# Decoder layer with self-attention, cross-attention and a routed mixture-of-experts feed-forward

A Trainium2 kernel in raw Bass, and a series of changes to it. Each change is traced through the code, then its result is given.

The kernel runs `B + 2` software-pipelined slots: slot `n` does self-attention for row `n`, cross-attention for row `n - 1`, and the second normalisation and router logits for row `n - 2`. The tensor engine writes matmuls and transposes into eight PSUM banks, the scalar and vector engines read them back, and the gpsimd engine prepares split operands. In slots `B` and `B + 1`, which have no self-attention, the table `FILL` inserts the first `NFILL` gate and up products of the experts: `gate_up(i)` on the tensor engine, `gate(i)` on the scalar engine and `hidden(i)` on the vector engine. `gu_bank(i)` picks the bank of each product. Every order between engines comes from counting semaphores such as `gated`, `silued` and `hid_done`.

## The inputs

The reference program's inputs, by name, type and shape:

~~~text
x: float32 [8, 128, 128]
ctx_1024: float32 [8, 128, 128]
mask_BxSxS2_ik1: int32 [8, 128, 128]
L0_attn_w_q: float32 [16, 64, 128]
L0_attn_w_k: float32 [16, 64, 128]
L0_attn_w_v: float32 [16, 64, 128]
L0_attn_w_o: float32 [128, 1024]
L0_xattn_Wq: float32 [128, 128]
L0_xattn_bq: float32 [128]
L0_xattn_Wk: float32 [128, 128]
L0_xattn_bk: float32 [128]
L0_xattn_Wv: float32 [128, 128]
L0_xattn_bv: float32 [128]
L0_xattn_Wo: float32 [128, 128]
L0_xattn_bo: float32 [128]
L0_ffn_router_w: float32 [8, 128]
L0_ffn_w_gate: float32 [8, 256, 128]
L0_ffn_w_up: float32 [8, 256, 128]
L0_ffn_w_down: float32 [8, 128, 256]
~~~

## The kernel

This version passes the check below. Parts that the changes do not touch are left out, as marked.

~~~python
from contextlib import ExitStack
import concourse.bass as bass
from concourse import mybir
F32 = mybir.dt.float32
F32R = mybir.dt.float32r
BF16 = mybir.dt.bfloat16
I32 = mybir.dt.int32
ALU = mybir.AluOpType
ACT = mybir.ActivationFunctionType
AX_X = mybir.AxisListType.X
P = 128
EPS = 1e-5
NEG = -1e30
JITTER2 = 0.02
def head_order(H):
    return [[8 * (g // 2) + g % 2 + 2 * i for i in range(4)] for g in range(H // 4)]
def spread(ap, axis, count):
    wide = ap.unsqueeze(axis)
    shape = list(wide.shape)
    shape[axis] = count
    return wide.broadcast_to(shape)
def build_decoder(nc, x, xT, ctxT, mask, wqT, wkT, wvT, woT, cwqT, cwkT, cwvT, cwoT, cbq, cbk, cbv, cbo,
                  parts, routerT, gateT, upT, down, out):
    B, S, D = x.shape
    H, DQ = 16, 64
    HC, DC = 16, 8
    E = routerT.shape[1]
    F = gateT.shape[1] // E
    NG = H // 4
    FB = F // P
    KB = E * FB
    CH = 256
    NCH = B * S // CH
    TB = CH // P
    WP = E * F // B
    GROUPS = head_order(H)
    ORDER = [("s", 0), ("s", 1), ("s", 2), ("c", 0), ("s", 3), ("c", 1), ("c", 2), ("c", 3)]
    CROSS_ONLY = [("c", j) for j in range(4)]
    AT_X2, AT_LOGITS, AT_CAT, AT_OUT = 1, 2, (3, 6), 7
    AT_K_FIRST = (0, 2)
    AT_X2_LAST, AT_LOGITS_LAST = 0, 0
    FILL = {(B, "start"): [0, 1], (B, "ccat"): [2], (B, "out"): [3], (B, "x1"): [4], (B, "q"): [5], (B, 0): [6, 7],
            (B, 1): [8], (B, 2): [9], (B, 3): [10], (B, 4): [11, 12, 13], (B + 1, "ccat"): [14],
            (B + 1, "out"): [15, 16, 17, 18], (B + 1, 0): [19, 20]}
    NFILL = 21
    assert sum(FILL.values(), []) == list(range(NFILL))
    def fill(n, place, work):
        for i in FILL.get((n, place), ()) if isinstance(n, int) else ():
            work(i)
    W_PARTS = [(0, slice(0, 512)), (1, slice(0, 512)), (0, slice(512, 1024)), (1, slice(512, 1024)), (2, slice(0, 1024))]
    W_SCALE = (DQ ** -0.5, 1.0, 1.0)
    WIDE = 10
    assert (S, D, H * DQ, HC * DC) == (P, P, 1024, D)
    with ExitStack() as ctx:
        def sb(name, shape, dt=F32):
            return ctx.enter_context(nc.sbuf_tensor(name, shape, dt))
        def sem(name):
            return ctx.enter_context(nc.semaphore(name))
        x_tok = sb("x_tok", [P, B, D])
        xT_all = sb("xT_all", [P, (B + 2) * S])
        ctxT_all = sb("ctxT_all", [P, (B + 2) * S])
        mask_add = sb("mask_add", [P, B, S], BF16)
        raw = sb("raw", [P, 2 * E * F])
# ... lines 64 to 135 left out
        NS = 4
        silu = probs_s[:].rearrange("p a h t -> p (a h t)").rearrange("p (a t) -> p a t", a=NS)
        hid = [raw[:].rearrange("p (k t) -> p k t", k=KB), qkT[:].rearrange("p a k t -> p (a k) t")]
        free_s = probsT_s[:].rearrange("p a h t -> p (a h t)")
        acc = free_s[:, 0:2 * TB * D].rearrange("p (c a d) -> p c a d", c=2, a=TB)
        y_out = free_s[:, 2 * TB * D:3 * TB * D].rearrange("p (a d) -> p a d", a=TB)
        keep1, keep2, hot1, hot2, s2 = [
            probs_c[:].rearrange("p a h t -> p (a h t)")[:, i * B * E:(i + 1) * B * E].rearrange("p (b e) -> p b e", b=B)
            for i in range(5)]
        stat3 = sb("stat3", [P, TB, 6])
        mv3 = sb("mv3", [P, TB, 4])
        bank = [ctx.enter_context(nc.psum_tensor(f"bank{i}", [P, 512], F32)) for i in range(8)]
        SA, SB_, SC, TA, TB_, TC, OS, OC = bank
        SCORES = (SA, SB_, SC)
        TURNED = (TA, TB_, TC)
        def q_bank(do_self):
            return SC if do_self else SB_
        def k_banks(first):
            return (OC, OC) if first else (SC, TC)
        Y_BANK = [TA, TB_, OS]
        def gu_bank(i):
            return (TC, SC, OS)[i % 3] if i < NFILL else (SA, SB_, SC, TC)[i % 4]
        ld_xT, ld_xT_rest, ld_wq, ld_wk, ld_wq_rest, ld_wk_rest, ld_wv, ld_cwqk, ld_x, ld_ctx, ld_mask, ld_wo, ld_cw, ld_gu, ld_down = [
            sem(f"ld_{n}") for n in "xT xT_rest wq wk wq_rest wk_rest wv cwqk x ctx mask wo cw gu down".split()]
        cw_ready = sem("cw_ready")
        stored = sem("stored")
        consts = sem("consts")
        mask_set = sem("mask_set")
        ones_set = sem("ones_set")
        w_hi_done = sem("w_hi_done")
        w_lo_done = sem("w_lo_done")
        gu_split = sem("gu_split")
        (x_split, qk_proj, qk_evac, v_proj, v_evac, rec_s, cat_norm, catT_ps, catT_evac, wo_s, res1_done, stat1_done,
         aggr1_done, var1_done, pow1_done, x1_ready) = [sem(n) for n in (
             "x_split qk_proj qk_evac v_proj v_evac rec_s cat_norm catT_ps catT_evac wo_s res1_done stat1_done "
             "aggr1_done var1_done pow1_done x1_ready").split()]
        scored = {k: sem(f"scored_{k}") for k in "sc"}
        maxed = {k: sem(f"maxed_{k}") for k in "sc"}
        exped = {k: sem(f"exped_{k}") for k in "sc"}
        turned = {k: sem(f"turned_{k}") for k in "sc"}
# ... lines 176 to 181 left out
        (ccatT_ps, ccatT_evac, wo_c, res2_done, stat2_done, aggr2_done, var2_done, pow2_done, x2_ready, x2T_ps,
         x2T_evac, logit_ps, logit_evac, x2_split) = [sem(n) for n in (
             "ccatT_ps ccatT_evac wo_c res2_done stat2_done aggr2_done var2_done pow2_done x2_ready x2T_ps "
             "x2T_evac logit_ps logit_evac x2_split").split()]
        (r_step, r_exp_in, r_exp, dense_ready, w_cur_set, acc_set, gated, silued, gate_done, hid_done, down_ps, combined, chained,
         stat3_done, aggr3_done, var3_done, pow3_done, y_ready) = [sem(n) for n in (
             "r_step r_exp_in r_exp dense_ready w_cur_set acc_set gated silued gate_done hid_done down_ps combined chained "
             "stat3_done aggr3_done var3_done pow3_done y_ready").split()]
        def groups(n, do_self):
            return [(k, g, n if k == "s" else n - 1) for k, g in (ORDER if do_self else CROSS_ONLY)]
        def banks(i, do_self):
            return (SCORES[i % 3], TURNED[i % 3]) if do_self else (SCORES[i % 2], TURNED[i % 2])
        def wait(eng, s, value):
            if not isinstance(value, int) or value > 0:
                eng.wait_ge(s, value)
        def wait_apart(eng, *waits):
            waits = [(s, v if isinstance(v, int) else eng.snap(eng.to_reg(v), min_val=0)) for s, v in waits]
            eng.wait_ge(consts, 2)
            for s, v in waits:
                wait(eng, s, v)
        def slots(eng, slot):
            slot(0, 0, True, False, False)
            slot(1, 1, True, True, False)
            with eng.Fori(1, B // 2) as pair:
                slot(pair * 2, 0, True, True, True)
                slot(pair * 2 + 1, 1, True, True, True)
            slot(B, 0, False, True, True)
            slot(B + 1, 1, False, False, True)
# ... lines 210 to 240 left out
        def _(pool):
            def split_x(n):
                wait_apart(pool, (v_proj, 2 * n), (ld_xT if isinstance(n, int) and n == 0 else ld_xT_rest, 16))
                src = xT_all[:, bass.ds(n * S, 2 * S)]
                pool.tensor_copy(x_hi[:], src).then_inc(x_split, 1)
                wait_apart(pool, (x_split, n + 1))
                pool.tensor_tensor(x_lo[:], src, x_hi[:].bitcast(F32), ALU.subtract).then_inc(x_split, 1)
            def split_ctx(n):
                wait_apart(pool, (ck_proj, n), (ld_ctx, 16))
                src = ctxT_all[:, bass.ds(n * S, 2 * S)]
                pool.tensor_copy(ctx_hi[:], src).then_inc(ctx_ready, 1)
                wait_apart(pool, (ctx_ready, n + 1))
                pool.tensor_tensor(ctx_lo[:], src, ctx_hi[:].bitcast(F32), ALU.subtract).then_inc(ctx_ready, 1)
# ... lines 254 to 277 left out
            def slot(n, odd, do_self, do_cross, do_post):
                m, l = n - 1, n - 2
                if do_cross:
                    pool.wait_ge(x1_ready, m + 1)
                    wait(pool, res2_done, m)
                    pool.tensor_tensor(x1bo[:], x1[:], cbrow[:, 1, :], ALU.add).then_inc(x1bo_done, 1)
                if do_post:
                    pool.wait_ge(var2_done, l + 1)
# ... lines 286 to 320 left out
        def _(act):
# ... lines 322 to 328 left out
            def exp(kind, g, n):
                masked, probs, nmax = (masked_s, probs_s, nmax_s) if kind == "s" else (masked_c, probs_c, nmax_c)
                act.wait_ge(maxed[kind], NG * n + g + 1)
                wait(act, turned[kind], NG * n + g - 1)
                for i in range(4):
                    last = act.activation(probs[:, g % 2, i, :], masked[:, g % 2, i, :], ACT.Exp, scale=-1.0,
                                          bias=nmax[:, 4 * g + i:4 * g + i + 1])
                last.then_inc(exped[kind], 1)
            def gate(i):
                act.wait_ge(gated, i + 1)
                wait(act, hid_done, i - NS + 1)
                g = gu_bank(i)[:, 0:CH]
                if i < NFILL:
                    act.activation(silu[:, i % NS, :], g, ACT.Tanh, scale=0.5).then_inc(silued, 1)
                else:
                    act.activation(silu[:, i % NS, :], g, ACT.Silu).then_inc(silued, 1)
            def slot(n, odd, do_self, do_cross, do_post):
                m, l = n - 1, n - 2
                def evac_qk(p):
                    act.wait_ge(qk_proj, 4 * n + p + 1)
                    act.copy(qkT[:, :, p, :], (SA, SB_)[p % 2][:].rearrange("p (a c) -> p a c", a=2)).then_inc(qk_evac, 1)
                def evac_x1T():
                    act.wait_ge(x1T_ps, m + 1)
                    act.copy(x1T[:], TB_[:, 0:S]).then_inc(x1T_evac, 1)
                def round_q():
                    if do_cross:
                        act.wait_ge(cq_evac, m + 1)
                        wait(act, stack_q, m)
                        act.activation(q_hi[:], q_f[:], ACT.Copy, scale=part[:, 0:1]).then_inc(q_hi_done, 1)
                def evac_v(c, b):
                    act.wait_ge(v_proj, 2 * n + c + 1)
                    act.copy(v_sb[:, 8 * c:8 * c + 8, 0:DQ], b[:].rearrange("p (h v) -> p h v", v=DQ)).then_inc(v_evac, 1)
                order = groups(n, do_self)
                live = {"s": do_self, "c": do_cross}
                def at(i):
                    if i < len(order) and live[order[i][0]]:
                        exp(*order[i])
                fill(n, "start", gate)
                first = isinstance(n, int) and n == 0
                def evac_k(a):
                    wait(act, stack_k, n)
                    if first:
                        act.wait_ge(ld_cw, 128)
                        act.wait_ge(cw_ready, 3)
                    act.wait_ge(ck_proj, n + a + 1)
                    for c in range(2):
                        s = 2 * a + c
                        last = act.activation(k_f[:, s, :], k_banks(first)[a][:, c * 2 * S:(c + 1) * 2 * S], ACT.Identity,
                                              bias=cb[:, 1, s:s + 1])
                    last.then_inc(ck_evac, 1)
                def round_k():
                    act.wait_ge(ck_evac, n + 2)
                    act.activation(k_hi[:], k_f[:], ACT.Copy, scale=part[:, 1:2]).then_inc(k_hi_done, 2)
                if do_self and not odd:
                    evac_qk(0)
                    evac_qk(1)
# ... lines 385 to 395 left out
                    evac_qk(7)
                    at(0)
                elif do_cross and odd:
                    at(0)
# ... lines 400 to 413 left out
                if do_self:
                    wait(act, mixed["s"], NG * n)
                    if first:
                        act.wait_ge(ones_set, 1)
                    evac_v(0, OS)
                    at(1)
                    if odd:
                        round_q()
                    evac_v(1, TC)
                if do_self and not odd and not first:
                    round_k()
                def evac_turned_c(i):
                    if i in range(len(order)) and order[i][0] == "c" and do_cross:
                        g = order[i][1]
                        act.wait_ge(turned["c"], NG * m + g + 1)
                        wait(act, mixed["c"], NG * m + g - 1)
                        act.copy(probsT_c[:, g % 2].rearrange("p h t -> p (h t)"),
                                 banks(i, do_self)[1][:]).then_inc(turned_evac["c"], 1)
                for i in range(len(order) + 1):
                    if do_self:
                        if i >= 2:
                            at(i)
                        evac_turned_c(i - 1)
                    else:
                        at(i + 1)
                        evac_turned_c(i)
                    if i == (AT_X2 + 1 if do_self else AT_X2_LAST) and do_post:
                        act.wait_ge(x2T_ps, l + 1)
                        act.copy(x2T_cur[:], OC[:, 0:S]).then_inc(x2T_evac, 1)
                    if first and i in AT_K_FIRST:
                        evac_k(AT_K_FIRST.index(i))
                        if i == AT_K_FIRST[1]:
                            round_k()
                    fill(n, i, gate)
            slots(act, slot)
            for i in range(NFILL, 2 * KB):
                gate(i)
                if i == min(NFILL + 11, 2 * KB - 1):
                    act.wait_ge(r_exp_in, 1)
                    act.activation(r_a[:, 4:6].rearrange("p a b e -> p (a b e)"),
                                   r_a[:, 0:2].rearrange("p a b e -> p (a b e)"), ACT.Exp).then_inc(r_exp, 1)
            for i in range(2 * KB, NCH * KB):
                gate(i)
        @block.vector
        def _(dve):
            dve.memset(v_sb[:], 1.0)
            dve.memset(cv[:], 1.0).then_inc(ones_set, 1)
            dve.wait_ge(ones_set, 1)
            for done, (i, cols) in enumerate(W_PARTS):
                dve.wait_ge(w_hi_done, done + 1)
                dve.scalar_tensor_tensor(out=w_lo[:, i, cols], in0=w_raw[:, i, cols], scalar=W_SCALE[i],
                                         in1=w_hi[:, i, cols].bitcast(F32), op0=ALU.mult,
                                         op1=ALU.subtract).then_inc(w_lo_done, 1)
            def group_max(kind, g, n, b):
                masked, nmax, add = (masked_s, nmax_s, causal) if kind == "s" else (masked_c, nmax_c, mask_cur)
                waits = [(scored[kind], NG * n + g + 1), (exped[kind], NG * n + g - 1)]
                if kind == "c" and g == 0:
                    waits.append((mask_ready, n + 1))
                wait_apart(dve, *waits)
                for i in range(4):
                    last = dve.tensor_tensor_reduce(
                        out=masked[:, g % 2, i, :], in0=b[:, i * S:(i + 1) * S], in1=add[:], scale=-1.0,
                        scalar=3e38, op0=ALU.add, op1=ALU.min, accum_out=nmax[:, 4 * g + i:4 * g + i + 1])
                last.then_inc(maxed[kind], 1)
            def evac_turned(kind, g, n, b):
                if kind == "c":
                    return
                dve.wait_ge(turned["s"], NG * n + g + 1)
                wait(dve, mixed["s"], NG * n + g - 1)
                dve.tensor_copy(probsT_s[:, g % 2].rearrange("p h t -> p (h t)"), b[:]).then_inc(turned_evac["s"], 1)
            def normalise_s(g, n):
                o = OS[:, 0:4 * (DQ + 1)].rearrange("p (h v) -> p h v", h=4)
                dve.wait_ge(mixed["s"], NG * n + g + 1)
                r = rsum_s[:, 4 * g:4 * g + 4]
                dve.reciprocal(r, o[:, :, DQ]).then_inc(rec_s, 1)
                dve.wait_ge(rec_s, NG * n + g + 1)
                dve.tensor_tensor(cat[:, g], o[:, :, 0:DQ], spread(r, 2, DQ),
                                  ALU.mult).then_inc(cat_norm, 1)
            def evac_catT(a, n):
                dve.wait_ge(catT_ps, 2 * n + a + 1)
                dve.tensor_copy(catT[:, 4 * a:4 * a + 4, :].rearrange("p c t -> p (c t)"), TC[:]).then_inc(catT_evac, 1)
            def statistics(res, stat, mv, sems, n):
                res_done, stat_done, aggr_done, var_done = sems
                dve.wait_ge(res_done, n + 1)
                dve.bn_stats(stat, res).then_inc(stat_done, 1)
                wait_apart(dve, (stat_done, n + 1))
                dve.bn_aggr(mv[:, 0:2], stat).then_inc(aggr_done, 1)
                dve.wait_ge(aggr_done, n + 1)
                dve.tensor_scalar(mv[:, 2:3], mv[:, 1:2], EPS, None, ALU.add).then_inc(var_done, 1)
            def hidden(i):
                c, k = i // KB, i % KB
                dve.wait_ge(silued, i + 1)
                wait(dve, down_ps, (c - 2) * E + k // FB + 1 if c >= 2 else 0)
                b, t = gu_bank(i), silu[:, i % NS, :]
                if i < NFILL:
                    dve.scalar_tensor_tensor(out=t, in0=t, scalar=1.0, in1=b[:, 0:CH], op0=ALU.add,
                                             op1=ALU.mult).then_inc(gate_done, 1)
                    dve.wait_ge(gate_done, i + 1)
                    dve.scalar_tensor_tensor(out=hid[c % 2][:, k, :], in0=t, scalar=0.5, in1=b[:, CH:2 * CH],
                                             op0=ALU.mult, op1=ALU.mult).then_inc(hid_done, 1)
                else:
                    dve.tensor_tensor(hid[c % 2][:, k, :], t, b[:, CH:2 * CH], ALU.mult).then_inc(hid_done, 1)
            def slot(n, odd, do_self, do_cross, do_post):
                m, l = n - 1, n - 2
                order = groups(n, do_self)
                live = {"s": do_self, "c": do_cross}
                def at(i, f):
                    if 0 <= i < len(order) and live[order[i][0]]:
                        f(*order[i], banks(i, do_self)[f is evac_turned])
                def normalise_x2():
                    dve.wait_ge(pow2_done, l + 1)
                    dve.tensor_scalar(x2_cur[:], res2[:], mv2[:, 0:1], mv2[:, 3:4], ALU.subtract,
                                      ALU.mult).then_inc(x2_ready, 1)
                def stack_of_q():
                    dve.wait_ge(q_hi_done, m + 1)
                    wait(dve, scored["c"], NG * m)
                    dve.scalar_tensor_tensor(out=q_stack[:], in0=q_f[:], scalar=part[:, 2:3], in1=q_hi[:].bitcast(F32),
                                             op0=ALU.mult, op1=ALU.add).then_inc(stack_q, 1)
                fill(n, "start", hidden)
                if odd:
                    at(0, group_max)
                if do_post:
                    dve.wait_ge(ccatT_ps, l + 1)
                    dve.tensor_copy(ccatT[:], TB_[:, 0:S]).then_inc(ccatT_evac, 1)
                    fill(n, "ccat", hidden)
                if odd:
                    at(1, group_max)
                if do_post:
                    dve.wait_ge(wo_c, l + 1)
                    dve.wait_ge(x1bo_done, l + 1)
                    dve.tensor_tensor(res2[:], OC[:, 0:D], x1bo[:], ALU.add).then_inc(res2_done, 1)
                    statistics(res2[:], stat2[:], mv2, (res2_done, stat2_done, aggr2_done, var2_done), l)
                    fill(n, "out", hidden)
                if do_cross:
                    if not do_post:
                        dve.wait_ge(cw_ready, 4)
                    dve.wait_ge(cq_proj, m + 1)
                    dve.tensor_tensor(q_f[:], q_bank(do_self)[:].rearrange("p (s t) -> p s t", s=4), spread(cbq_sb[:], 2, S),
                                      ALU.add).then_inc(cq_evac, 1)
                fill(n, "x1", hidden)
                if do_cross and odd:
                    dve.wait_ge(cv_proj, m + 2)
                    dve.wait_ge(ld_cw, 128)
                    wait(dve, mixed["c"], NG * m)
                    for a in range(2):
                        last = dve.tensor_tensor(cv[:, a * HC:(a + 1) * HC, 0:DC],
                                                 TB_[:, a * D:(a + 1) * D].rearrange("p (h v) -> p h v", v=DC),
                                                 cbrow[:, 0, :].rearrange("p (h v) -> p h v", v=DC), ALU.add)
                    last.then_inc(cv_evac, 2)
                if do_self and not odd:
                    at(0, group_max)
                    at(1, group_max)
                if do_cross:
                    stack_of_q()
                if not do_self:
                    normalise_x2()
                if not do_self:
                    at(0, group_max)
                    at(1, group_max)
                fill(n, "q", hidden)
                for i in range(len(order) + 1):
                    at(i + 2, group_max)
                    at(i, evac_turned)
                    if i == AT_X2 - 1 and do_post and do_self:
                        normalise_x2()
                    if i >= 1 and order[i - 1][0] == "s" and do_self:
                        normalise_s(order[i - 1][1], n)
                    if i in AT_CAT and do_self:
                        evac_catT(AT_CAT.index(i), n)
                    if i < len(order):
                        fill(n, i, hidden)
                    if i == (AT_LOGITS if do_self else AT_LOGITS_LAST) and do_post:
                        dve.wait_ge(logit_ps, l + 1)
                        dve.tensor_copy(logits[:, bass.ds(l, 1), :].rearrange("p a e -> p (a e)"),
                                        OC[:, 0:E]).then_inc(logit_evac, 1)
                if do_self and not odd:
                    dve.wait_ge(k_hi_done, n + 2)
                    wait(dve, scored["c"], NG * n)
                    dve.scalar_tensor_tensor(out=k_stack[:], in0=k_f[:], scalar=part[:, 3:4], in1=k_hi[:].bitcast(F32),
                                             op0=ALU.mult, op1=ALU.add).then_inc(stack_k, 2)
                if do_self:
                    dve.wait_ge(wo_s, n + 1)
                    dve.wait_ge(ld_x, 16)
                    dve.tensor_tensor(res1[:], OS[:, 0:D], x_tok[:, bass.ds(n, 1), :].rearrange("p a d -> p (a d)"),
                                      ALU.add).then_inc(res1_done, 1)
                    statistics(res1[:], stat1[:], mv1, (res1_done, stat1_done, aggr1_done, var1_done), n)
                if do_cross:
                    o = OC[:, 0:HC * (DC + 1)].rearrange("p (h v) -> p h v", h=HC)
                    dve.wait_ge(mixed["c"], NG * m + NG)
                    dve.reciprocal(rsum_c[:], o[:, :, DC]).then_inc(rec_c, 1)
                    dve.wait_ge(rec_c, m + 1)
                    dve.tensor_tensor(ccat[:], o[:, :, 0:DC], spread(rsum_c[:], 2, DC),
                                      ALU.mult).then_inc(ccat_norm, 1)
                fill(n, len(order), hidden)
                if do_self:
                    dve.wait_ge(pow1_done, n + 1)
                    wait(dve, x1T_ps, n)
                    wait(dve, x1bo_done, n)
                    dve.tensor_scalar(x1[:], res1[:], mv1[:, 0:1], mv1[:, 3:4], ALU.subtract,
                                      ALU.mult).then_inc(x1_ready, 1)
            slots(dve, slot)
            steps = [0]
            def step(ins):
                steps[0] += 1
                ins.then_inc(r_step, 1)
                two, third = (steps[0] - 1) // 3, (steps[0] - 1) % 3
                if third < 2 and NFILL + 2 * two + third < 2 * KB:
                    hidden(NFILL + 2 * two + third)
                dve.wait_ge(r_step, steps[0])
# ... lines 623 to 625 left out
            def wide(v):
                return spread(v, 2, E)
            tt = dve.tensor_tensor
            dve.wait_ge(logit_evac, B)
            def one_hot(dst, scores, top):
                step(tt(dst, scores, wide(top), ALU.is_equal))
                step(tt(dst, dst, pos[:], ALU.mult))
                step(dve.tensor_reduce(i1, dst, AX_X, ALU.min))
                step(tt(dst, pos[:], wide(i1), ALU.is_equal))
            def far(dst, diff, top):
                step(dve.scalar_tensor_tensor(out=dst, in0=s, scalar=-1.0, in1=s, op0=ALU.mult, op1=ALU.max))
                step(tt(dst, dst, wide(top), ALU.max))
                step(dve.scalar_tensor_tensor(out=dst, in0=dst, scalar=-JITTER2, in1=diff, op0=ALU.mult,
                                              op1=ALU.is_le))
# ... lines 640 to 660 left out
            def combine(c, e):
# ... lines 662 to 665 left out
                for tb in range(TB):
                    b = c * TB + tb
                    if e == 0:
                        wait(dve, y_ready, b - 2 * TB + 1)
                    else:
                        dve.wait_ge(combined, (ce - 1) * TB + tb + 1)
# ... lines 672 to 675 left out
            def statistics_of_y(c, tb):
                b = c * TB + tb
                dve.wait_ge(combined, (c * E + E - 1) * TB + tb + 1)
                dve.bn_stats(stat3[:, tb, :], acc[:, c % 2, tb, :]).then_inc(stat3_done, 1)
                dve.wait_ge(stat3_done, b + 1)
                dve.bn_aggr(mv3[:, tb, 0:2], stat3[:, tb, :]).then_inc(aggr3_done, 1)
                dve.wait_ge(aggr3_done, b + 1)
                dve.tensor_scalar(mv3[:, tb, 2:3], mv3[:, tb, 1:2], EPS, None, ALU.add).then_inc(var3_done, 1)
            def normalise_y(c, tb):
                b = c * TB + tb
                dve.wait_ge(pow3_done, b + 1)
                wait(dve, stored, 16 * TB * c)
                dve.tensor_scalar(y_out[:, tb, :], acc[:, c % 2, tb, :], mv3[:, tb, 0:1], mv3[:, tb, 3:4],
                                  ALU.subtract, ALU.mult).then_inc(y_ready, 1)
            for c in range(NCH + 1):
                for e in range(E if c < NCH else 3):
                    if c + e:
                        if e == 0:
# ... lines 694 to 696 left out
                    if c + 2 < NCH:
                        for fb in range(FB):
                            hidden((c + 2) * KB + e * FB + fb)
                    if c and e == 1:
                        for tb in range(TB):
                            statistics_of_y(c - 1, tb)
                    if c and e == 2:
                        for tb in range(TB):
                            normalise_y(c - 1, tb)
        @block.tensor
        def _(pe):
            def split_product(dst, w, xs, start=True):
                (wh, wl), (xh, xl) = w, xs
                pe.matmul(dst, wh, xh, start=start, stop=False)
                pe.matmul(dst, wh, xl, start=False, stop=False)
                return pe.matmul(dst, wl, xh, start=False, stop=True)
            def gate_up(i):
                c, k = i // KB, i % KB
                b = gu_bank(i)
                if i == 2:
                    pe.wait_ge(res1_done, B)
                if k == 0:
                    pe.wait_ge(x2_split, 2 * TB * (c + 1))
                    if c == 0:
                        pe.wait_ge(gu_split, 2 * B)
                wait(pe, hid_done, max([j + 1 for j in range(i) if gu_bank(j) is b], default=0))
                toks = slice(c * CH, (c + 1) * CH)
                cols = slice(k * P, (k + 1) * P)
                for a in range(2):
                    last = split_product(b[:, a * CH:(a + 1) * CH], (gu_hi[:, a, cols], gu_lo[:, a, cols]),
                                         (x2T_hi[:, toks], x2T_lo[:, toks]))
                last.then_inc(gated, 1)
            def keep_warm(times):
                for _ in range(times):
                    pe.matmul(OC[:], x_hi[:, 0:S], w_hi[:, 2, 0:512], start=True, stop=True)
            def score_s(g, n, half, b):
                if not half and g < 2:
                    pe.wait_ge(qk_evac, 4 * n + 7 + g)
                for i, h in enumerate(GROUPS[g]):
                    rows, toks = slice(64 * (h % 2), 64 * (h % 2) + 64), slice(half * S, (half + 1) * S)
                    last = pe.matmul(b[:, i * S:(i + 1) * S], qkT[rows, 0, h // 2, toks], qkT[rows, 1, h // 2, toks],
                                     start=True, stop=True)
                last.then_inc(scored["s"], 1)
            def score_c(j, m, half, b):
                if j == 0:
                    pe.wait_ge(stack_q, m + 1)
                    pe.wait_ge(stack_k, m + 2 - half)
                rows = slice(32 * j, 32 * j + 32)
                for i in range(4):
                    last = pe.matmul(b[:, i * S:(i + 1) * S], q_stack[rows, i, :],
                                     k_stack[rows, i, half * S:(half + 1) * S], start=True, stop=True)
                last.then_inc(scored["c"], 1)
            def turn(kind, g, n, b):
                probs = probs_s if kind == "s" else probs_c
                pe.wait_ge(exped[kind], NG * n + g + 1)
                for i in range(4):
                    last = pe.transpose(b[:, i * S:(i + 1) * S], probs[:, g % 2, i, :], ident[:])
                last.then_inc(turned[kind], 1)
            def mix_s(g, n):
                pe.wait_ge(turned_evac["s"], NG * n + g + 1)
                if g == 0:
                    pe.wait_ge(v_evac, 2 * n + 2)
                else:
                    pe.wait_ge(cat_norm, NG * n + g)
                for i, h in enumerate(GROUPS[g]):
                    last = pe.matmul(OS[:, i * (DQ + 1):(i + 1) * (DQ + 1)], probsT_s[:, g % 2, i, :], v_sb[:, h, :],
                                     start=True, stop=True)
                last.then_inc(mixed["s"], 1)
            def mix_c(j, m, half):
                pe.wait_ge(turned_evac["c"], NG * m + j + 1)
                for i in range(4):
                    h = 4 * j + i
                    last = pe.matmul(OC[:, h * (DC + 1):(h + WIDE) * (DC + 1)], probsT_c[:, j % 2, i, :],
                                     cv[:, half * HC + h:half * HC + h + WIDE, :].rearrange("p h v -> p (h v)"),
                                     start=True, stop=True)
                last.then_inc(mixed["c"], 1)
            def turn_cat(a, n):
                pe.wait_ge(cat_norm, NG * n + 2 * a + 2)
                for i in range(4):
                    g, half = 2 * a + i // 2, i % 2
                    last = pe.transpose(TC[:, i * P:(i + 1) * P],
                                        cat[:, g, 2 * half:2 * half + 2, :].rearrange("p h v -> p (h v)"), ident[:])
                last.then_inc(catT_ps, 1)
            def slot(n, odd, do_self, do_cross, do_post):
                m, l = n - 1, n - 2
                first = isinstance(n, int) and n == 0
                def project_qk(p):
                    b = (SA, SB_)[p % 2]
                    if p == 0:
                        pe.wait_ge(x_split, n + 2)
                        if first:
                            pe.wait_ge(consts, 2)
                    if first and p in (0, 4):
                        pe.wait_ge(w_lo_done, 2 if p == 0 else 4)
                    if p >= 2:
                        pe.wait_ge(qk_evac, 4 * n + p - 1)
                    cols = slice(p * P, (p + 1) * P)
                    for a in range(2):
                        last = split_product(b[:, a * 2 * S:(a + 1) * 2 * S], (w_hi[:, a, cols], w_lo[:, a, cols]),
                                             (x_hi[:], x_lo[:]))
                    last.then_inc(qk_proj, 1)
                def project_v(c):
                    b = (OS, TC)[c]
                    if first:
                        pe.wait_ge(w_lo_done, 5)
                    if c == 0:
                        wait(pe, res1_done, n)
                    elif not odd and not first:
                        pe.wait_ge(ck_evac, n + 2)
                    cols, toks = slice(c * 512, (c + 1) * 512), slice(odd * S, (odd + 1) * S)
                    pe.matmul(b[:], x_hi[:, toks], w_hi[:, 2, cols], start=True, stop=False)
                    pe.matmul(b[:], x_hi[:, toks], w_lo[:, 2, cols], start=False, stop=False)
                    pe.matmul(b[:], x_lo[:, toks], w_hi[:, 2, cols], start=False, stop=True).then_inc(v_proj, 1)
                def turn_ccat():
                    pe.wait_ge(ccat_norm, l + 1)
                    pe.transpose(TB_[:, 0:S], ccat[:].rearrange("p h v -> p (h v)"), ident[:]).then_inc(ccatT_ps, 1)
                def project_out_c():
                    pe.wait_ge(ccatT_evac, l + 1)
                    pe.matmul(OC[:, 0:D], ccatT[:], cwo_sb[:], start=True, stop=True).then_inc(wo_c, 1)
                def turn_x1():
                    pe.wait_ge(x1_ready, m + 1)
                    if do_post:
                        pe.wait_ge(ccatT_evac, l + 1)
                    pe.transpose(TB_[:, 0:S], x1[:], ident[:]).then_inc(x1T_ps, 1)
                def turn_x2():
                    pe.wait_ge(x2_ready, l + 1)
                    pe.transpose(OC[:, 0:S], x2_cur[:], ident[:]).then_inc(x2T_ps, 1)
                def project_kc(a):
                    b = k_banks(first)[a]
                    if first and a:
                        pe.wait_ge(ck_evac, 1)
                    pe.wait_ge(ctx_ready, n + 2)
                    if first:
                        pe.wait_ge(cw_ready, 2)
                    for c in range(2):
                        s = 2 * a + c
                        last = split_product(b[:, c * 2 * S:(c + 1) * 2 * S], (cwk_hi[:, s, :], cwk_lo[:, s, :]),
                                             (ctx_hi[:], ctx_lo[:]))
                    last.then_inc(ck_proj, 1)
                def project_vc():
                    pe.wait_ge(x1T_evac, m + 1)
                    pe.wait_ge(ctx_copied, m + 2)
                    for a in range(2):
                        last = pe.matmul(TB_[:, a * D:(a + 1) * D], ctx_cur[:, a * S:(a + 1) * S], cwv_sb[:], start=True,
                                         stop=True)
                    last.then_inc(cv_proj, 2)
                def project_qc():
                    pe.wait_ge(x1T_evac, m + 1)
                    if do_self and not odd:
                        pe.wait_ge(ck_evac, n + 1)
                    for s in range(4):
                        last = pe.matmul(q_bank(do_self)[:, s * S:(s + 1) * S], cwq_sb[:, s, :], x1T[:], start=True, stop=True)
                    last.then_inc(cq_proj, 1)
                order = groups(n, do_self)
                live = {"s": do_self, "c": do_cross}
                def score(i):
                    if i < len(order):
                        kind, g, row = order[i]
                        if i == (2 if do_self else 1) and do_cross:
                            pe.wait_ge(cq_evac, m + 1)
                        if do_cross and not do_self and i >= 2:
                            pe.wait_ge(maxed["c"], NG * m + i - 1)
                        if live[kind]:
                            (score_s if kind == "s" else score_c)(g, row, odd if kind == "s" else 1 - odd,
                                                                  banks(i, do_self)[0])
                fill(n, "start", gate_up)
                if not odd:
                    if do_self:
                        project_qk(0)
                        project_qk(1)
                        if not first:
                            project_kc(0)
                    if do_post:
                        turn_ccat()
                        fill(n, "ccat", gate_up)
                    if do_self:
                        project_qk(2)
                        if not first:
                            project_kc(1)
                    if do_post:
                        project_out_c()
                        fill(n, "out", gate_up)
                    if do_self:
                        project_qk(3)
                    if do_cross:
                        turn_x1()
                        fill(n, "x1", gate_up)
                    if do_self:
                        project_qk(4)
                    if do_cross:
                        project_qc()
                        fill(n, "q", gate_up)
                    if do_self:
                        project_qk(5)
# ... lines 891 to 957 left out
            def down_product(c, e):
                ce = c * E + e
                pe.wait_ge(hid_done, (ce + 1) * FB)
                wait(pe, combined, TB * (ce - 2))
                for tb in range(TB):
                    for fb in range(FB):
                        last = pe.matmul(Y_BANK[ce % 3][:, tb * P:(tb + 1) * P],
                                         hid[c % 2][:, e * FB + fb, tb * P:(tb + 1) * P], down_sb[:, e * FB + fb, :],
                                         start=(fb == 0), stop=(fb == FB - 1))
                last.then_inc(down_ps, 1)
# ... lines 968 to 976 left out
def kernel(**inputs):
# ... lines 978 to 981 left out
    B, S, D = a["x"].shape
    w_o = a["L0_attn_w_o"]
    H, DQ, _ = a["L0_attn_w_q"].shape
    E, F, _ = a["L0_ffn_w_gate"].shape
# ... lines 986 to 1017 left out
    args = [nc.dram_tensor(f"in_{k}", v.shape, mybir.dt.from_np(v.dtype), kind="ExternalInput").ap()
            for k, v in laid.items()]
    out = nc.dram_tensor("out_0", (B, S, D), F32, kind="ExternalOutput").ap()
# ... lines 1021 to 1024 left out
~~~

## The check

Each version is built for the chip and then run in the instruction-level simulator with its race detector on. The run must end, and the outputs must be finite and agree with the reference within bounds. A version can fail by a data race (a PSUM bank conflict among them), a semaphore race, a deadlock, NaN or inf, wrong values, a read of memory that it has not written, or a refusal by the build. The simulator fills memory that was never written with NaN and refuses most reads of bytes that still belong to an earlier tile.

## Change 1, to the kernel above

~~~diff
--- before.py
+++ after.py
@@ -713,8 +713,6 @@
             def gate_up(i):
                 c, k = i // KB, i % KB
                 b = gu_bank(i)
-                if i == 2:
-                    pe.wait_ge(res1_done, B)
                 if k == 0:
                     pe.wait_ge(x2_split, 2 * TB * (c + 1))
                     if c == 0:
~~~

The change removes the wait for `res1_done` to reach `B` that `gate_up` made at `i == 2`, before its first write to `OS`. Two things are to be checked: whether the read of `OS` into `res1` in slot `B - 1` is ordered before the matmuls of `gate_up(2)`, and whether each later reuse of `OS` by `gate_up` follows the `hidden` call that reads it.

Slot `B - 1` has `do_self`, and there the vector engine adds `OS[:, 0:D]` into `res1`, which raises `res1_done` to `B`. `statistics` follows and opens with `dve.wait_ge(res_done, n + 1)`, here `B`. Only then comes the product into `ccat`; slots 1 to `B` raise `ccat_norm` once each, so this raise makes it `B - 1`. On the tensor engine `gate_up(2)` stands at `(B, "ccat")`, directly after `turn_ccat()`, whose `pe.wait_ge(ccat_norm, l + 1)` asks for `B - 1` with `l = B - 2`. The read of `OS` is finished when that wait passes.

`gu_bank` gives `OS` to products 2, 5, 8, 11, 14, 17 and 20. For each of the last six the search returns `i - 2`: `gate_up(5)` waits for `hid_done` at 3, `gate_up(20)` for 18. `hidden(j)` raises `hid_done` with its last read, `b[:, CH:2 * CH]`, and has itself waited for `silued` at `j + 1`, which `gate(j)` raises with its own read. Both readers are done before each new write.

Verdict: it passes the check.

Result: the version passed the check.

## Change 2, on top of change 1

~~~diff
--- before.py
+++ after.py
@@ -39,10 +39,10 @@
     AT_X2, AT_LOGITS, AT_CAT, AT_OUT = 1, 2, (3, 6), 7
     AT_K_FIRST = (0, 2)
     AT_X2_LAST, AT_LOGITS_LAST = 0, 0
-    FILL = {(B, "start"): [0, 1], (B, "ccat"): [2], (B, "out"): [3], (B, "x1"): [4], (B, "q"): [5], (B, 0): [6, 7],
-            (B, 1): [8], (B, 2): [9], (B, 3): [10], (B, 4): [11, 12, 13], (B + 1, "ccat"): [14],
-            (B + 1, "out"): [15, 16, 17, 18], (B + 1, 0): [19, 20]}
-    NFILL = 21
+    FILL = {(B, "ccat"): [0], (B, "out"): [1], (B, "x1"): [2], (B, "q"): [3, 4], (B, 0): [5, 6], (B, 1): [7],
+            (B, 2): [8], (B, 3): [9], (B, 4): [10, 11], (B + 1, "ccat"): [12, 13], (B + 1, "out"): [14, 15, 16, 17],
+            (B + 1, 0): [18, 19]}
+    NFILL = 20
     assert sum(FILL.values(), []) == list(range(NFILL))
     def fill(n, place, work):
         for i in FILL.get((n, place), ()) if isinstance(n, int) else ():
@@ -363,7 +363,6 @@
                 def at(i):
                     if i < len(order) and live[order[i][0]]:
                         exp(*order[i])
-                fill(n, "start", gate)
                 first = isinstance(n, int) and n == 0
                 def evac_k(a):
                     wait(act, stack_k, n)
@@ -448,7 +447,7 @@
             slots(act, slot)
             for i in range(NFILL, 2 * KB):
                 gate(i)
-                if i == min(NFILL + 11, 2 * KB - 1):
+                if i == NFILL + 11:
                     act.wait_ge(r_exp_in, 1)
                     act.activation(r_a[:, 4:6].rearrange("p a b e -> p (a b e)"),
                                    r_a[:, 0:2].rearrange("p a b e -> p (a b e)"), ACT.Exp).then_inc(r_exp, 1)
@@ -529,7 +528,6 @@
                     wait(dve, scored["c"], NG * m)
                     dve.scalar_tensor_tensor(out=q_stack[:], in0=q_f[:], scalar=part[:, 2:3], in1=q_hi[:].bitcast(F32),
                                              op0=ALU.mult, op1=ALU.add).then_inc(stack_q, 1)
-                fill(n, "start", hidden)
                 if odd:
                     at(0, group_max)
                 if do_post:
@@ -572,8 +570,8 @@
                     at(1, group_max)
                 fill(n, "q", hidden)
                 for i in range(len(order) + 1):
+                    at(i, evac_turned)
                     at(i + 2, group_max)
-                    at(i, evac_turned)
                     if i == AT_X2 - 1 and do_post and do_self:
                         normalise_x2()
                     if i >= 1 and order[i - 1][0] == "s" and do_self:
@@ -717,7 +715,7 @@
                     pe.wait_ge(x2_split, 2 * TB * (c + 1))
                     if c == 0:
                         pe.wait_ge(gu_split, 2 * B)
-                wait(pe, hid_done, max([j + 1 for j in range(i) if gu_bank(j) is b], default=0))
+                wait(pe, hid_done, i - 2 if i < NFILL else i - 3)
                 toks = slice(c * CH, (c + 1) * CH)
                 cols = slice(k * P, (k + 1) * P)
                 for a in range(2):
@@ -857,7 +855,6 @@
                         if live[kind]:
                             (score_s if kind == "s" else score_c)(g, row, odd if kind == "s" else 1 - odd,
                                                                   banks(i, do_self)[0])
-                fill(n, "start", gate_up)
                 if not odd:
                     if do_self:
                         project_qk(0)
~~~

The change drops the `"start"` fills, lowers `NFILL` to 20, runs `evac_turned` before `group_max`, fixes the `r_exp` position, and makes `gate_up` wait for `hid_done` by a formula. Two things are to be checked: whether that count covers the last `hidden` reading each bank, also across `NFILL`, and whether `evac_turned` can wait on `turned["s"]` before the next `group_max` without a cycle.

With `NFILL` at 20, `gu_bank` gives `SC` to each `i` below 20 with `i % 3 == 1`, the last being 19, and from 20 on to each `i` with `i % 4 == 2`, the first being 22. `gate(19)` reads `SC` for its Tanh, and `hidden(19)` then reads it and raises `hid_done` to 20. `gate_up(22)` writes `SC` after waiting for `i - 3`, which is 19. That count certifies `hidden(18)`, whose bank was `TC`.

`gate(19)` waits for `gated` at 20 and `hid_done` at 16, so it can still be reading when 19 is reached. The matmuls of product 22 then enter `SC` under that read. The Trainium skill's PSUM page says two engines on one bank and quadrant collide, and the reader gets wrong data.

The order of `evac_turned` closes no circle. It awaits `turned["s"]` of group `i`; `turn` awaits that group's `exped`, and `exp` its `maxed`, from a `group_max` that the vector engine has issued before it. The data race is on `SC`.

Verdict: it fails with a data race.

Result: the version failed with a data race.

~~~text
PsumBankConflict: PSUM bank conflict (core 0): PE WRITE(bank2) and the earlier Activation READ(bank2) both use PSUM bank 2, partitions 0-31, and nothing orders them: the earlier instruction is Activation instruction #409 and engine PE is only synchronized with Activation instructions through #408. Two engines may not access one 2048-byte PSUM bank within the same 32-partition quadrant at the same time, reads included and whether or not their bytes overlap (here partitions 0-127 on Activation and 0-127 on PE): the bank is one single-ported RAM per partition and the hardware does not arbitrate. On trn2 the NEFF runs to completion and NRT reports TRAINIUM_NC_ERROR_TYPE_PSUM_COLLISION (NRT_EXEC_COMPLETED_WITH_ERR, code 1004), a colliding read can return corrupted data and a colliding Activation or DVE write is mostly dropped; measured for every pairing of a PE write, an Activation read or write and a DVE read or write in one block, clean across quadrants and across banks. Order the two with a semaphore wait, or put them on different banks. (neuron-cc's scheduler fences such pairs, in a pass concourse does not run; Tile serializes the accesses to each PSUM bank.)
[cut]
~~~

## Change 3, to the kernel above

~~~diff
--- before.py
+++ after.py
@@ -448,7 +448,7 @@
             slots(act, slot)
             for i in range(NFILL, 2 * KB):
                 gate(i)
-                if i == min(NFILL + 11, 2 * KB - 1):
+                if i == NFILL + 11:
                     act.wait_ge(r_exp_in, 1)
                     act.activation(r_a[:, 4:6].rearrange("p a b e -> p (a b e)"),
                                    r_a[:, 0:2].rearrange("p a b e -> p (a b e)"), ACT.Exp).then_inc(r_exp, 1)
@@ -719,7 +719,7 @@
                     pe.wait_ge(x2_split, 2 * TB * (c + 1))
                     if c == 0:
                         pe.wait_ge(gu_split, 2 * B)
-                wait(pe, hid_done, max([j + 1 for j in range(i) if gu_bank(j) is b], default=0))
+                wait(pe, hid_done, i - 2 if i < NFILL else i - 3)
                 toks = slice(c * CH, (c + 1) * CH)
                 cols = slice(k * P, (k + 1) * P)
                 for a in range(2):
~~~

The change places the router's exponential at `i == NFILL + 11` without the cap and replaces the bank search in `gate_up` with the counts `i - 2` and `i - 3` on `hid_done`. Two things are to be checked: whether `NFILL + 11` lies within the loop that ends at `2 * KB`, and whether each count covers the last `hidden` that reads the bank being overwritten.

`hid[1]` lays its `KB` blocks over `qkT`, whose two sets of eight blocks make 16, so `2 * KB` is at most 32. `NFILL + 11` is 32, and `range(NFILL, 2 * KB)` stops below it. The condition is never true, and this line never issues the exponential or raises `r_exp`. That fault lies in a loop entered after `slots(act, slot)`; the next one involves `gate(19)`, issued inside slot `B + 1`, and is met first.

Below 21, `SC` belongs to each `i` with `i % 3 == 1`, the last being 19. From 21 on it belongs to `i % 4 == 2`, the first being 22. Freeing `SC` for `gate_up(22)` takes `hidden(19)`, so `hid_done` at 20, but `i - 3` is 19 and certifies `hidden(18)`, which read `TC`.

`gate(19)` waits for `gated` at 20 and `hid_done` at 16, and neither holds back product 22. The tensor engine can write `SC` before or during that Tanh's read, so the two engines race on the bank.

Verdict: it fails with a data race.

Result: the version failed with a data race.

~~~text
PsumBankConflict: PSUM bank conflict (core 0): Activation READ(bank2) and the earlier PE WRITE(bank2) both use PSUM bank 2, partitions 0-31, and nothing orders them: the earlier instruction is PE instruction #1426 and engine Activation is only synchronized with PE instructions through #1407. Two engines may not access one 2048-byte PSUM bank within the same 32-partition quadrant at the same time, reads included and whether or not their bytes overlap (here partitions 0-127 on PE and 0-127 on Activation): the bank is one single-ported RAM per partition and the hardware does not arbitrate. On trn2 the NEFF runs to completion and NRT reports TRAINIUM_NC_ERROR_TYPE_PSUM_COLLISION (NRT_EXEC_COMPLETED_WITH_ERR, code 1004), a colliding read can return corrupted data and a colliding Activation or DVE write is mostly dropped; measured for every pairing of a PE write, an Activation read or write and a DVE read or write in one block, clean across quadrants and across banks. Order the two with a semaphore wait, or put them on different banks. (neuron-cc's scheduler fences such pairs, in a pass concourse does not run; Tile serializes the accesses to each PSUM bank.)
[cut]
~~~
